# Attention normalisation moved from VectorE to ScalarE, VectorE step reordered, and the expert-bias matmuls moved behind the first hidden projection

A Trainium2 kernel in raw Bass, reviewed for correctness before it was run.

## The reference

~~~python
import numpy as np
import jax
import jax.numpy as jnp
def _softmax(x, axis=-1):
    return jax.nn.softmax(x, axis=axis)
def _gelu(x):
    return jax.nn.gelu(x, approximate=True)
def _silu(x):
    return jax.nn.silu(x)
def _sigmoid(x):
    return jax.nn.sigmoid(x)
def _layernorm(x, axis=-1, eps=1e-05):
    m = jnp.mean(x, axis=axis, keepdims=True)
    v = jnp.var(x, axis=axis, keepdims=True)
    return (x - m) / jnp.sqrt(v + eps)
def _scatter_add(tgt, idx, src, axis=0):
    return tgt.at[idx].add(src)
def _segment_sum(src, seg, n):
    return jax.ops.segment_sum(src, seg, n)
kernel_name = 'mk_adj_ffn_d1_adj_r2_af7ca8'
def setup_inputs(seed: int=0):
    np.random.seed(seed)
    _w = jnp.asarray
    def _rec_inputs():
        import jax
        import jax.numpy as jnp
        _gk = jax.random.key(seed)
        x = 7.22e-05 + 1 * jax.random.normal(jax.random.fold_in(_gk, 1), (16, 512, 128), jnp.float32)
        _w = (1.0 + jnp.arange(512, dtype=jnp.float32)) ** (-0.5)
        _w = _w / _w.mean()
        _pij = jnp.clip(0.00390625 * _w[:, None] * _w[None, :], 0.0, 1.0)
        _a = jax.random.uniform(jax.random.fold_in(_gk, 2), (16, 512, 512)) < _pij
        adj = _a.astype(jnp.int32)
        return (x, adj)
    x, adj = _rec_inputs()
    def _L0_gnn_setup():
        import jax, jax.numpy as jnp
        import numpy as np
        B, N, IN_F, OUT_F = (32, 512, 128, 128)
        ALPHA = 0.2
        NEG_INF = -9000000000000000.0
        key = jax.random.key(seed)
        k1, k2, k3, k4 = jax.random.split(key, 4)
        h = jax.random.normal(k1, (B, N, IN_F), dtype=jnp.float32)
        adj = jax.random.randint(k2, (B, N, N), 0, 2, dtype=jnp.int32)
        W = jax.random.normal(k3, (OUT_F, IN_F), dtype=jnp.float32) * 0.05
        a = jax.random.normal(k4, (1, 2 * OUT_F), dtype=jnp.float32) * 0.05
        return {'h': h, 'adj': adj, 'W': W, 'a': a}
    _L0_gnn_all = _L0_gnn_setup()
    _L0_gnn_in = {k: v for k, v in _L0_gnn_all.items() if k in ('W', 'a')}
    del _L0_gnn_all
    def _L0_ffn_setup():
        import math
        import jax, jax.numpy as jnp
        import numpy as np
        CAPACITY_FACTOR = 1.25
        TOP_K = 2
        LN_EPS = 1e-05
        def _layer_norm(x, gamma, beta):
            mu = jnp.mean(x, axis=-1, keepdims=True)
            var = jnp.var(x, axis=-1, keepdims=True)
            return (x - mu) * jax.lax.rsqrt(var + LN_EPS) * gamma + beta
        key = jax.random.key(seed)
        ks = jax.random.split(key, 4)
        B, S, D, F, E = (8, 2048, 128, 256, 8)
        x = jax.random.normal(ks[0], (B, S, D), dtype=jnp.float32)
        Wr = jax.random.normal(ks[1], (D, E), dtype=jnp.float32) / np.sqrt(D)
        br = jnp.zeros((E,), jnp.float32)
        W1 = jax.random.normal(ks[2], (E, D, F), dtype=jnp.float32) / np.sqrt(D)
        b1 = jnp.zeros((E, F), jnp.float32)
        W2 = jax.random.normal(ks[3], (E, F, D), dtype=jnp.float32) / np.sqrt(F)
        b2 = jnp.zeros((E, D), jnp.float32)
        gamma = jnp.ones((D,), jnp.float32)
        beta = jnp.zeros((D,), jnp.float32)
        return {'x': x, 'Wr': Wr, 'br': br, 'W1': W1, 'b1': b1, 'W2': W2, 'b2': b2, 'gamma': gamma, 'beta': beta}
    _L0_ffn_all = _L0_ffn_setup()
    _L0_ffn_in = {k: v for k, v in _L0_ffn_all.items() if k in ('Wr', 'br', 'W1', 'b1', 'W2', 'b2', 'gamma', 'beta')}
    del _L0_ffn_all
    return {'x': x, 'adj': adj, 'L0_gnn_W': _L0_gnn_in['W'], 'L0_gnn_a': _L0_gnn_in['a'], 'L0_ffn_Wr': _L0_ffn_in['Wr'], 'L0_ffn_br': _L0_ffn_in['br'], 'L0_ffn_W1': _L0_ffn_in['W1'], 'L0_ffn_b1': _L0_ffn_in['b1'], 'L0_ffn_W2': _L0_ffn_in['W2'], 'L0_ffn_b2': _L0_ffn_in['b2'], 'L0_ffn_gamma': _L0_ffn_in['gamma'], 'L0_ffn_beta': _L0_ffn_in['beta']}
def reference(x, adj, L0_gnn_W, L0_gnn_a, L0_ffn_Wr, L0_ffn_br, L0_ffn_W1, L0_ffn_b1, L0_ffn_W2, L0_ffn_b2, L0_ffn_gamma, L0_ffn_beta):
    import jax
    import jax.numpy as jnp
    def _L0_gnn_ref(h, adj, W, a):
        import jax, jax.numpy as jnp
        import numpy as np
        B, N, IN_F, OUT_F = (32, 512, 128, 128)
        ALPHA = 0.2
        NEG_INF = -9000000000000000.0
        Wh = jnp.einsum('bni,oi->bno', h, W)
        a1 = a[0, :OUT_F]
        a2 = a[0, OUT_F:]
        si = Wh @ a1
        sj = Wh @ a2
        e = jax.nn.leaky_relu(si[:, :, None] + sj[:, None, :], negative_slope=ALPHA)
        attention = jnp.where(adj > 0, e, NEG_INF)
        attention = jax.nn.softmax(attention, axis=-1)
        h_prime = jnp.einsum('bij,bjo->bio', attention, Wh)
        return jax.nn.elu(h_prime)
    def _L0_ffn_ref(x, Wr, br, W1, b1, W2, b2, gamma, beta):
        import math
        import jax, jax.numpy as jnp
        import numpy as np
        CAPACITY_FACTOR = 1.25
        TOP_K = 2
        LN_EPS = 1e-05
        def _layer_norm(x, gamma, beta):
            mu = jnp.mean(x, axis=-1, keepdims=True)
            var = jnp.var(x, axis=-1, keepdims=True)
            return (x - mu) * jax.lax.rsqrt(var + LN_EPS) * gamma + beta
        B, S, D = x.shape
        E = Wr.shape[1]
        N = B * S
        K = TOP_K
        logits = jnp.mean(x, axis=1) @ Wr + br
        routing_weights = jax.nn.softmax(logits, axis=-1)
        capacity = float(math.ceil(N * CAPACITY_FACTOR / E))
        expected_loads = routing_weights.sum(axis=0) * (N / B)
        scale = jnp.where(expected_loads > capacity, capacity / expected_loads, 1.0)
        routing_weights = jax.nn.softmax(routing_weights * scale, axis=-1)
        rw_tok = jnp.broadcast_to(routing_weights[:, None, :], (B, S, E)).reshape(N, E)
        top_w, top_i = jax.lax.top_k(rw_tok, K)
        top_w = jax.nn.softmax(top_w, axis=-1)
        xf = x.reshape(N, D)
        h = jax.nn.gelu(jnp.einsum('nd,edf->enf', xf, W1) + b1[:, None, :], approximate=False)
        y = jnp.einsum('enf,efd->end', h, W2) + b2[:, None, :]
        w_dense = jnp.zeros((N, E), x.dtype).at[jnp.arange(N)[:, None], top_i].add(top_w)
        out = jnp.einsum('ne,end->nd', w_dense, y).reshape(B, S, D)
        out = _layer_norm(out + x, gamma, beta)
        return out
    x = x + _L0_gnn_ref(_layernorm(x, axis=-1), adj, L0_gnn_W, L0_gnn_a)
    x = x + _L0_ffn_ref(_layernorm(x, axis=-1), L0_ffn_Wr, L0_ffn_br, L0_ffn_W1, L0_ffn_b1, L0_ffn_W2, L0_ffn_b2, L0_ffn_gamma, L0_ffn_beta)
    return x
_drawn_inputs = setup_inputs
def setup_inputs(seed=0):
    import zlib
    import numpy as np
    out = dict(_drawn_inputs(seed))
    spreads = {'L0_ffn_br': (0.0, 0.1),
     'L0_ffn_b1': (0.0, 0.381),
     'L0_ffn_b2': (0.0, 0.28),
     'L0_ffn_gamma': (1.0, 0.2),
     'L0_ffn_beta': (0.0, 0.1)}
    factors = {}
    for name, (base, spread) in spreads.items():
        noise = np.random.default_rng([zlib.crc32(name.encode()), seed]).standard_normal(out[name].shape)
        drawn = base * np.exp(spread * noise) if base else spread * noise
        out[name] = jnp.asarray(drawn.astype(out[name].dtype))
    for name, factor in factors.items():
        out[name] = (out[name] * factor).astype(out[name].dtype)
    return out
~~~

## The kernel before

This version passed the check below.

Parts that the change does not touch are left out, as marked.

~~~python
from contextlib import ExitStack
import concourse.bass as bass
from concourse import mybir
F32 = mybir.dt.float32
BF16 = mybir.dt.bfloat16
I32 = mybir.dt.int32
U32 = mybir.dt.uint32
ALU = mybir.AluOpType
ACT = mybir.ActivationFunctionType
AX_X = mybir.AxisListType.X
P = 128
MASKED = float(2**53)
ALPHA = 0.2
LN_EPS = 1e-5
CAPACITY_FACTOR = 1.25
TOP_K = 2
def batch_at(half, n):
    h = half + n // 2
    return 2 * h + n % 2, h, n % 2
def gat_moe_kernel(nc, x, adj, gnn_w, gnn_a, w_router, b_router, w1, b1, w2, b2, gamma, beta, out):
    B, N, D = x.shape
    E, _, F = w1.shape
    T = N // P
    FC = F // P
    KC = TOP_K * FC
    WHX = D + 2
    BANK = 512
# ... lines 28 to 32 left out
    with ExitStack() as ctx:
        def sb(name, shape, dt=F32):
            return ctx.enter_context(nc.sbuf_tensor(name, shape, dt))
        def psum(name, shape, dt=F32):
            return ctx.enter_context(nc.psum_tensor(name, shape, dt))
        def sem(name):
            return ctx.enter_context(nc.semaphore(name))
# ... lines 40 to 129 left out
        r2_ps = banks[:, 1, :]
        b2_ps = banks[:, 4:8, :].rearrange("p b (u d) -> p (b u) d", d=D)
        hid_ps = [banks[:, i, :] for i in range(4)]
        y_ps = [banks[:, 4, :], banks[:, 5, :]]
# ... lines 134 to 149 left out
        s_xn = sem("xn_ready")
        s_xt_ps = sem("xn_transposed")
        s_xt = sem("xnt_ready")
        s_wh_ps = sem("wh_in_psum")
        s_wh = sem("whx_ready")
        s_dst = sem("dst_in_psum")
        s_mask = sem("mask_ready")
        s_md = sem("masked_dst_ready")
        s_dch = sem("vector_chain")
        s_shift = sem("shifts_ready")
        s_leaky = sem("leaky_ready")
        s_logit = sem("logit_ready")
        s_lt = sem("logits_transposed")
        s_prob = sem("probs_ready")
        s_av = sem("attended")
        s_hatt = sem("h_att_ready")
        s_hexp = sem("h_exp_ready")
        s_x1 = sem("x1_ready")
        s_bn2 = sem("bn2_stats")
        s_mv2 = sem("mean_var2")
        s_x2 = sem("x2_ready")
        s_x1b = sem("x1b_ready")
        s_x2t_ps = sem("x2_transposed")
        s_x2t = sem("x2t_ready")
        s_x2k = [sem("x2_kept0"), sem("x2_kept1")]
        s_rps = sem("router_psum")
        s_rdve = sem("router_vector")
        s_ract = sem("router_scalar")
        s_idx = sem("expert_row_ready")
        s_b2mix = sem("b2_mix_ready")
        s_w1 = [sem("w1_loaded0"), sem("w1_loaded1")]
# ... lines 181 to 192 left out
        s_store = [sem("out_stored0"), sem("out_stored1")]
        def pipeline(engine, step, first, last, lead, lag):
            lo = first + lead + (first + lead) % 2
            hi = last - lag + 1
            hi -= hi % 2
            for i in range(first, lo):
# ... lines 199 to 209 left out
        FIRST, LAST = -2, B + 1
        LEAD, LAG = 6, 4
# ... lines 212 to 215 left out
        def _(sp):
# ... lines 217 to 234 left out
            load_adj(0, 1)
            sp.dma_start(beta_less_one[:], beta.rearrange("(a d) -> a d", a=1).to_broadcast([P, D])).then_inc(s_gb, 16)
            sp.dma_start(gamma_bc[:], gamma.rearrange("(a d) -> a d", a=1).to_broadcast([P, D])).then_inc(s_gb, 16)
            sp.dma_start(wr_sb[:], w_router).then_inc(s_rw, 16)
            sp.dma_start(br_sb[:], b_router.rearrange("(a e) -> a e", a=1).to_broadcast([B, E])).then_inc(s_rw, 16)
            sp.dma_start(b1_sb[:], b1).then_inc(s_rw, 16)
            sp.dma_start(b2_sb[:], b2).then_inc(s_rw, 16)
            load_x(0, 2)
            load_x(0, 3)
            def step(half, n):
# ... lines 245 to 248 left out
                if in_range(half, n - 2):
                    b, h, par = batch_at(half, n - 2)
                    sp.wait_ge(s_x2, T * b + T)
                    sp.wait_ge(s_x1, 2 * b + 2)
                    waits_met(sp)
                    sp.dma_start(x_all[:, b, :], x2s[par][:]).then_inc(s_x2k[par], 16)
# ... lines 255 to 277 left out
        def _(pool):
# ... lines 279 to 284 left out
            nc.gpsimd.iota(expert_iota[:], pattern=[[1, E]], base=0, channel_multiplier=0,
                           allow_small_or_imprecise_dtypes=True).then_inc(s_const, 1)
            pool.wait_ge(s_const, 3)
            def norm1_scalars(half, n):
# ... lines 289 to 295 left out
                waits_met(pool)
                nc.gpsimd.tensor_scalar(veps1[:], mv1[par][:, :, 1], LN_EPS, 1.0, ALU.add, ALU.mult).then_inc(s_pch1, 1)
                pool.wait_ge(s_pch1, base + 1)
                nc.gpsimd.tensor_tensor(rstd1[par][:], veps1[:], minus_half[:], ALU.pow).then_inc(s_pch1, 1)
                pool.wait_ge(s_pch1, base + 2)
                nc.gpsimd.tensor_tensor(mr1[:], mv1[par][:, :, 0], rstd1[par][:], ALU.mult).then_inc(s_pch1, 1)
                pool.wait_ge(s_pch1, base + 3)
                waits_met(pool)
                nc.gpsimd.tensor_scalar(nb1[par][:], mr1[:], -1.0, 0.0, ALU.mult, ALU.add).then_inc(s_rstd1, 2)
            def norm2(half, n):
                b, h, par = batch_at(half, n)
                base = 3 * b
                if isinstance(half, int) and b == 0:
                    pool.wait_ge(s_gb, 32)
                    nc.gpsimd.tensor_scalar(beta_less_one[:], beta_less_one[:], -1.0, 1.0, ALU.add,
                                            ALU.mult).then_inc(s_const, 1)
                    pool.wait_ge(s_const, 4)
                if not isinstance(half, int) or b >= 1:
# ... lines 314 to 318 left out
                waits_met(pool)
                nc.gpsimd.tensor_scalar(veps2[:], mv2[par][:, :, 1], LN_EPS, 1.0, ALU.add, ALU.mult).then_inc(s_pch2, 1)
                nc.gpsimd.tensor_scalar(nm2[:], mv2[par][:, :, 0], -1.0, 0.0, ALU.mult, ALU.add).then_inc(s_pch2, 1)
                pool.wait_ge(s_pch2, base + 2)
                nc.gpsimd.tensor_tensor(rstd2[:], veps2[:], minus_half[:], ALU.pow).then_inc(s_pch2, 1)
                pool.wait_ge(s_pch2, base + 3)
                waits_met(pool)
                for t in range(T):
                    tile = slice(t * D, (t + 1) * D)
                    nc.gpsimd.tensor_scalar(x2s[par][:, tile], x1s[par][:, tile], nm2[:, t:t + 1], rstd2[:, t:t + 1],
                                            ALU.add, ALU.mult).then_inc(s_x2, 1)
                nc.gpsimd.tensor_tensor(x1b_all[:, b, :].rearrange("p (t d) -> p t d", t=T),
                                        x1s[par][:].rearrange("p (t d) -> p t d", t=T),
                                        beta_less_one[:].unsqueeze(1).to_broadcast([P, T, D]), ALU.add).then_inc(s_x1b, 1)
            def step(half, n):
                if in_range(half, n - 2):
# ... lines 335 to 338 left out
            def step2(half, n):
                if in_range(half, n):
# ... lines 341 to 347 left out
                    nc.gpsimd.tensor_tensor(x2b[par].rearrange("p (t d) -> p t d", t=T),
                                            x_all[:, b, :].rearrange("p (t d) -> p t d", t=T),
                                            b2_mix[:, b, :].unsqueeze(1).to_broadcast([P, T, D]), ALU.add).then_inc(s_x2b, 1)
                if in_range(half, n - 1):
                    b, h, par = batch_at(half, n - 1)
# ... lines 353 to 357 left out
                    waits_met(pool)
                    nc.gpsimd.tensor_scalar(veps3[:], mv3[par][:, :, 1], LN_EPS, 1.0, ALU.add, ALU.mult).then_inc(s_pch3, 1)
                    pool.wait_ge(s_pch3, b + 1)
                    nc.gpsimd.tensor_tensor(rstd3[par][:], veps3[:], minus_half[:], ALU.pow).then_inc(s_rstd3, 1)
            pipeline(pool, step2, 0, B, 4, 2)
        @block.vector
        def _(dve):
            nc.vector.memset(ones[:], 1.0).then_inc(s_dconst, 1)
            for i in range(2):
                nc.vector.memset(whx[i][:], 1.0).then_inc(s_dconst, 1)
            def stats1(half, n):
                b, h, par = batch_at(half, n)
                dve.wait_ge(s_x[par], 16 * h + 16)
# ... lines 371 to 382 left out
            def make_mask(half, n):
                b, h, par = batch_at(half, n)
                dve.wait_ge(s_adj[par], 16 * h + 16)
                if not isinstance(half, int) or b >= 1:
                    dve.wait_ge(s_md, T * b)
                nc.vector.tensor_scalar(mask[:].rearrange("p t (c k) -> p t c k", c=T),
                                        adj_sb[par][:].rearrange("p t (k c) -> p t c k", c=T),
                                        0.0, -MASKED, ALU.is_le, ALU.mult).then_inc(s_mask, 1)
            def masked_max(half, n):
                b, h, par = batch_at(half, n)
                dve.wait_ge(s_mask, b + 1)
                if not isinstance(half, int) or b >= 1:
                    dve.wait_ge(s_logit, T * b)
                    dve.wait_ge(s_leaky, T * b)
                    dve.wait_ge(s_dch, 4 * b)
                dve.wait_ge(s_dst, b + 1)
                waits_met(dve)
                for t in range(T):
                    nc.vector.tensor_tensor_reduce(out=masked_dst[:, t, :], in0=mask[:, t, :], in1=dst_ps, scale=1.0,
                                                   scalar=-3e38, op0=ALU.add, op1=ALU.max,
                                                   accum_out=dst_max[:, t:t + 1]).then_inc(s_md, 1)
            def shifts(half, n):
                b, h, par = batch_at(half, n)
                src = whx[par][:, :, 0]
                dve.wait_ge(s_wh, b + 1)
                dve.wait_ge(s_md, T * b + T)
                nc.vector.tensor_tensor(z_max[:], src, dst_max[:], ALU.add).then_inc(s_dch, 1)
                dve.wait_ge(s_dch, 4 * b + 1)
                nc.vector.scalar_tensor_tensor(out=row_max[:], in0=z_max[:], scalar=ALPHA, in1=z_max[:],
                                               op0=ALU.mult, op1=ALU.max).then_inc(s_dch, 1)
                dve.wait_ge(s_dch, 4 * b + 2)
                nc.vector.tensor_tensor(shift_pos[:], src, row_max[:], ALU.subtract).then_inc(s_dch, 1)
                nc.vector.scalar_tensor_tensor(out=shift_neg[:], in0=src, scalar=ALPHA, in1=row_max[:],
                                               op0=ALU.mult, op1=ALU.subtract).then_inc(s_dch, 1)
            def logits(half, n):
                b, h, par = batch_at(half, n)
                dve.wait_ge(s_dch, 4 * b + 4)
                for t in range(T):
                    dve.wait_ge(s_leaky, T * b + t + 1)
                    if not isinstance(half, int) or b >= 1:
                        dve.wait_ge(s_lt, T * (b - 1) + t + 1)
                    nc.vector.scalar_tensor_tensor(out=logit[:, t, :], in0=masked_dst[:, t, :],
                                                   scalar=shift_pos[:, t:t + 1], in1=leaky[:, t, :],
                                                   op0=ALU.add, op1=ALU.max).then_inc(s_logit, 1)
            def normalize(half, n):
                b, h, par = batch_at(half, n)
                dve.wait_ge(s_av, T * b + T)
                if not isinstance(half, int) or b >= 1:
                    dve.wait_ge(s_hatt, 2 * b)
                    dve.wait_ge(s_hexp, b)
                    dve.wait_ge(s_x1, 2 * b)
                nc.vector.reciprocal(inv_sum[:], av_ps[:, :, D]).then_inc(s_hatt, 1)
                dve.wait_ge(s_hatt, 2 * b + 1)
                nc.vector.tensor_tensor(h_att[:], av_ps[:, :, 0:D], inv_sum[:].unsqueeze(2).to_broadcast([P, T, D]),
                                        ALU.mult).then_inc(s_hatt, 1)
            def residual1(half, n):
                b, h, par = batch_at(half, n)
                dve.wait_ge(s_hatt, 2 * b + 2)
                nc.vector.scalar_tensor_tensor(out=x1_part[:], in0=h_att[:].rearrange("p t d -> p (t d)"), scalar=0.0,
                                               in1=x_all[:, b, :], op0=ALU.max, op1=ALU.add).then_inc(s_x1, 1)
                dve.wait_ge(s_hexp, b + 1)
                dve.wait_ge(s_x1, 2 * b + 1)
                if not isinstance(half, int) or b >= 2:
                    dve.wait_ge(s_x1b, b - 1)
                    dve.wait_ge(s_bn2, T * (b - 1))
                nc.vector.scalar_tensor_tensor(out=x1s[par][:], in0=h_exp[:], scalar=1.0, in1=x1_part[:],
                                               op0=ALU.min, op1=ALU.add).then_inc(s_x1, 1)
            def stats2(half, n):
                b, h, par = batch_at(half, n)
                dve.wait_ge(s_x1, 2 * b + 2)
                if not isinstance(half, int) or b >= 1:
                    dve.wait_ge(s_mv2, T * b)
                if not isinstance(half, int) or b >= 2:
                    dve.wait_ge(s_x2, T * (b - 1))
                for t in range(T):
                    nc.vector.bn_stats(bn2[:, t, :], x1s[par][:, t * D:(t + 1) * D]).then_inc(s_bn2, 1)
            def aggregate2(half, n):
                b, h, par = batch_at(half, n)
                dve.wait_ge(s_bn2, T * b + T)
                waits_met(dve)
                for t in range(T):
                    nc.vector.bn_aggr(mv2[par][:, t, :], bn2[:, t, :]).then_inc(s_mv2, 1)
            def step(half, n):
                if in_range(half, n):
                    masked_max(half, n)
                    shifts(half, n)
                if in_range(half, n - 1):
                    normalize(half, n - 1)
                if in_range(half, n + 1):
                    make_mask(half, n + 1)
                if in_range(half, n):
                    logits(half, n)
                if in_range(half, n - 1):
                    residual1(half, n - 1)
                    stats2(half, n - 1)
                if in_range(half, n + 2):
                    stats1(half, n + 2)
                if in_range(half, n - 1):
                    aggregate2(half, n - 1)
                if in_range(half, n + 2):
                    aggregate1(half, n + 2)
            pipeline(dve, step, FIRST, LAST, LEAD, LAG)
            rc = [0]
            def link(ins):
                rc[0] += 1
                ins.then_inc(s_rdve, 1)
                dve.wait_ge(s_rdve, rc[0])
            def row_softmax(src, dst, s, n_act):
                link(nc.vector.reduce_max(s[:, 0:1], src, AX_X))
                link(nc.vector.tensor_scalar(s[:, 1:2], s[:, 0:1], -1.0, None, ALU.mult))
                dve.wait_ge(s_ract, n_act)
                link(nc.vector.reduce_sum(s[:, 2:3], r_exp[:], AX_X))
                link(nc.vector.reciprocal(s[:, 3:4], s[:, 2:3]))
                link(nc.vector.tensor_scalar(dst, r_exp[:], s[:, 3:4], None, ALU.mult))
            dve.wait_ge(s_rw, 64)
            dve.wait_ge(s_rps, 1)
            link(nc.vector.scalar_tensor_tensor(out=r_logit[:], in0=r_ps[0:B, 0:E], scalar=1.0 / N, in1=br_sb[:],
                                                op0=ALU.mult, op1=ALU.add))
            row_softmax(r_logit[:], r_weight[:], r_s1, 1)
            dve.wait_ge(s_rps, 2)
            link(nc.vector.tensor_scalar(r_scale[:], r2_ps[0:B, 0:E], float(N), None, ALU.mult))
            link(nc.vector.reciprocal(r_scale[:], r_scale[:]))
            link(nc.vector.tensor_scalar(r_scale[:], r_scale[:], capacity, 1.0, ALU.mult, ALU.min))
            link(nc.vector.tensor_tensor(r_scaled[:], r_weight[:], r_scale[:], ALU.mult))
            row_softmax(r_scaled[:], r_weight[:], r_s2, 2)
            link(nc.vector.max(top_val[:], r_weight[:]))
            link(nc.vector.max_index(top_idx[:], top_val[:], r_weight[:]))
            link(nc.vector.tensor_copy(top_idxf[:], top_idx[:]))
            for k in range(TOP_K):
                link(nc.vector.tensor_scalar(idx_diag[:, :, k], ident[0:B, 0:B], top_idxf[:, k:k + 1], None, ALU.mult))
            router_steps["indexed"] = rc[0]
            link(nc.vector.tensor_tensor(top_w[:, 0:1], top_val[:, 1:2], top_val[:, 0:1], ALU.subtract))
            dve.wait_ge(s_rps, 3)
            nc.vector.tensor_copy(expert_row[:], r2_ps[0:1, 0:B * TOP_K]).then_inc(s_idx, 1)
            dve.wait_ge(s_ract, 3)
# ... lines 518 to 526 left out
            router_ready = rc[0]
            dve.wait_ge(s_rps, 4)
            for k in range(TOP_K):
                link(nc.vector.tensor_copy(onehot_t[:, :, k], r_ps[0:E, 16 * k:16 * k + B]))
            link(nc.vector.tensor_copy(w_dense_t[:], r_ps[0:E, 32:32 + B]))
            link(nc.vector.tensor_copy(gate_bc[:], r_ps[:, 64:64 + B * TOP_K]))
            transposed = rc[0]
            dve.wait_ge(s_rps, 5)
            link(nc.vector.tensor_copy(b1_sel[:], r2_ps[:, 64:64 + FC * B * TOP_K].rearrange("p (c n) -> p c n", c=FC)))
            router_steps["ready"], router_steps["transposed"], router_steps["selected"] = router_ready, transposed, rc[0]
            dve.wait_ge(s_rps, 6)
            nc.vector.tensor_copy(b2_mix[:], b2_ps).then_inc(s_b2mix, 1)
            def scale_w2(half, n):
                b, h, par = batch_at(half, n)
# ... lines 541 to 543 left out
                for k in range(TOP_K):
                    nc.vector.tensor_scalar(w2s[par][:, k], w2r[par][:, k], gate_bc[:, bass.ds(b * TOP_K + k, 1)], None,
                                            ALU.mult).then_inc(s_w2, 1)
            def stats3(half, n):
                b, h, par = batch_at(half, n)
                dve.wait_ge(s_y, b + 1)
                dve.wait_ge(s_x2b, b + 1)
                if not isinstance(half, int) or b >= 2:
                    dve.wait_ge(s_zg, T * (b - 1))
                nc.vector.tensor_tensor(zs[par], y_ps[par], x2b[par], ALU.add).then_inc(s_z, 1)
                dve.wait_ge(s_z, b + 1)
                if not isinstance(half, int) or b >= 1:
# ... lines 556 to 564 left out
            def finish(half, n):
# ... lines 566 to 569 left out
                for t in range(T):
                    tile = slice(t * D, (t + 1) * D)
                    nc.vector.scalar_tensor_tensor(out=zg[:, tile], in0=zs[par][:, tile], scalar=mv3[par][:, t, 0:1],
                                                   in1=gamma_bc[:], op0=ALU.subtract, op1=ALU.mult).then_inc(s_zg, 1)
                dve.wait_ge(s_rstd3, b + 1)
                if not isinstance(half, int) or b >= 2:
                    dve.wait_ge(s_store[par], 16 * h)
                for t in range(T):
                    tile = slice(t * D, (t + 1) * D)
                    dve.wait_ge(s_zg, T * b + t + 1)
                    nc.vector.scalar_tensor_tensor(out=out_sb[par][:, tile], in0=zg[:, tile],
                                                   scalar=rstd3[par][:, t:t + 1],
                                                   in1=x1b_all[:, b, t * D:(t + 1) * D], op0=ALU.mult,
                                                   op1=ALU.add).then_inc(s_o, 1)
            dve.wait_ge(s_gb, 32)
            dve.wait_ge(s_x1b, B)
# ... lines 586 to 595 left out
        def _(act):
            act.wait_ge(s_gw, 48)
            nc.scalar.copy(a_dst_wide[:], a_dst[:, 0:1].to_broadcast([P, P])).then_inc(s_prep, 1)
            act.wait_ge(s_prep_ps, 1)
            nc.scalar.copy(wh_weights[:, 0:D + 1], tr_ps[:, 0:D + 1]).then_inc(s_prep, 1)
            nc.scalar.copy(dst_weights[:], dst_ps[:, 0:P]).then_inc(s_prep, 1)
            def norm1(half, n):
                b, h, par = batch_at(half, n)
                act.wait_ge(s_rstd1, 2 * b + 2)
                if not isinstance(half, int) or b >= 1:
                    act.wait_ge(s_xt_ps, b)
                for t in range(T):
                    nc.scalar.activation(xn[:, t, :], x_all[:, b, t * D:(t + 1) * D], ACT.Identity,
                                         bias=nb1[par][:, t:t + 1], scale=rstd1[par][:, t:t + 1]).then_inc(s_xn, 1)
            def copy_xnt(half, n):
                b, h, par = batch_at(half, n)
                act.wait_ge(s_xt_ps, b + 1)
                if not isinstance(half, int) or b >= 1:
                    act.wait_ge(s_dst, b)
                nc.scalar.copy(xnt[:], tr_ps).then_inc(s_xt, 1)
            def copy_wh(half, n):
                b, h, par = batch_at(half, n)
                act.wait_ge(s_wh_ps, b + 1)
                if isinstance(half, int) and b < 2:
                    act.wait_ge(s_dconst, 3)
                if not isinstance(half, int) or b >= 2:
                    act.wait_ge(s_av, T * (b - 1))
                    act.wait_ge(s_dch, 4 * (b - 1))
                nc.scalar.copy(whx[par][:, :, 0:D + 1], wh_ps[:, :, 0:D + 1]).then_inc(s_wh, 1)
            def leaky_part(half, n):
                b, h, par = batch_at(half, n)
                act.wait_ge(s_dch, 4 * b + 4)
                if not isinstance(half, int) or b >= 1:
                    act.wait_ge(s_logit, T * b)
                for t in range(T):
                    nc.scalar.activation(leaky[:, t, :], masked_dst[:, t, :], ACT.Identity,
                                         bias=shift_neg[:, t:t + 1], scale=ALPHA).then_inc(s_leaky, 1)
            def exp_h(half, n):
                b, h, par = batch_at(half, n)
                act.wait_ge(s_hatt, 2 * b + 2)
                if not isinstance(half, int) or b >= 1:
                    act.wait_ge(s_x1, 2 * b)
                nc.scalar.activation(h_exp[:], h_att[:].rearrange("p t d -> p (t d)"), ACT.Exp).then_inc(s_hexp, 1)
            def probs(half, n):
                b, h, par = batch_at(half, n)
                for t in range(T):
                    act.wait_ge(s_lt, T * b + t + 1)
                    if not isinstance(half, int) or b >= 1:
                        act.wait_ge(s_av, T * (b - 1) + t + 1)
                    nc.scalar.activation(prob_t[:, t, :], lt_ps[t % 2], ACT.Exp).then_inc(s_prob, 1)
            def copy_x2t(half, n):
                b, h, par = batch_at(half, n)
                act.wait_ge(s_x2t_ps, b + 1)
                nc.scalar.activation(x2t_all[:, b, :], tr_ps, ACT.Copy,
                                     accum_out=x2_sum[:, bass.ds(b, 1)]).then_inc(s_x2t, 1)
            def step(half, n):
                if in_range(half, n + 1):
                    norm1(half, n + 1)
                    copy_xnt(half, n + 1)
                if in_range(half, n):
                    leaky_part(half, n)
                if in_range(half, n - 1):
                    exp_h(half, n - 1)
                if in_range(half, n + 1):
                    copy_wh(half, n + 1)
                if in_range(half, n):
                    probs(half, n)
                if in_range(half, n - 2):
                    copy_x2t(half, n - 2)
            pipeline(act, step, FIRST, LAST, LEAD, LAG)
            act.wait_ge(s_rdve, 3)
            nc.scalar.activation(r_exp[:], r_logit[:], ACT.Exp, bias=r_s1[:, 1:2]).then_inc(s_ract, 1)
            act.wait_ge(s_rdve, 12)
            nc.scalar.activation(r_exp[:], r_scaled[:], ACT.Exp, bias=r_s2[:, 1:2]).then_inc(s_ract, 1)
            act.wait_ge(s_rdve, router_steps["indexed"] + 1)
            nc.scalar.activation(top_w[:, 1:2], top_w[:, 0:1], ACT.Exp).then_inc(s_ract, 1)
            act.wait_ge(s_ract, 3)
            nc.scalar.activation(r_exp[:], r_logit[:], ACT.Gelu).then_inc(s_ract, 1)
            act.wait_ge(s_rdve, router_steps["selected"])
            def step2(half, n):
                if in_range(half, n):
                    b, h, par = batch_at(half, n)
                    if not isinstance(half, int) or b >= 2:
                        act.wait_ge(s_y, b - 1)
                    for kc in range(KC):
                        k, c = kc // FC, kc % FC
                        act.wait_ge(s_hid_ps, KC * b + kc + 1)
                        nc.scalar.activation(hidden[par][:, kc, :], hid_ps[kc], ACT.Gelu,
                                             bias=b1_sel[:, c, bass.ds(b * TOP_K + k, 1)]).then_inc(s_hid, 1)
                if in_range(half, n - 2):
                    b, h, par = batch_at(half, n - 2)
                    act.wait_ge(s_o, T * b + T)
                    act.dma_start(out_dram[b], out_sb[par].rearrange("p (t d) -> p t d", t=T)).then_inc(s_store[par], 16)
            pipeline(act, step2, 0, B + 1, 4, 2)
            for par in range(2):
                act.wait_ge(s_store[par], 16 * (B // 2))
        @block.tensor
        def _(pe):
# ... lines 694 to 697 left out
            nc.tensor.matmul(tr_ps[:, 0:1], gnn_w_sb[:], a_src[:], start=True, stop=True)
            nc.tensor.matmul(dst_ps[:, 0:P], gnn_w_sb[:], a_dst_wide[:], start=True, stop=True).then_inc(s_prep_ps, 1)
            pe.wait_ge(s_prep, 3)
            def transpose_xn(half, n):
# ... lines 702 to 706 left out
                for t in range(T):
                    pe.wait_ge(s_xn, T * b + t + 1)
                    last = nc.tensor.transpose(tr_ps[:, t * P:(t + 1) * P], xn[:, t, :], ident[:])
                last.then_inc(s_xt_ps, 1)
            def project(half, n):
                b, h, par = batch_at(half, n)
                pe.wait_ge(s_xt, b + 1)
                if not isinstance(half, int) or b >= 1:
                    pe.wait_ge(s_wh, b)
                for t in range(T):
                    last = nc.tensor.matmul(wh_ps[:, t, 0:D + 1], xnt[:, t * P:(t + 1) * P], wh_weights[:],
                                            start=True, stop=True)
                last.then_inc(s_wh_ps, 1)
                if not isinstance(half, int) or b >= 1:
                    pe.wait_ge(s_md, T * b)
                nc.tensor.matmul(dst_ps, dst_weights[:], xnt[:], start=True, stop=True).then_inc(s_dst, 1)
            def transpose_x2(half, n):
                b, h, par = batch_at(half, n)
# ... lines 725 to 731 left out
                for t in range(T):
                    last = nc.tensor.transpose(tr_ps[:, t * P:(t + 1) * P], x2s[par][:, t * D:(t + 1) * D], ident[:])
                last.then_inc(s_x2t_ps, 1)
            def transpose_logits(half, n, t):
                b, h, par = batch_at(half, n)
                pe.wait_ge(s_logit, T * b + t + 1)
                if not isinstance(half, int) or T * b + t >= 2:
                    pe.wait_ge(s_prob, T * b + t - 1)
                for c in range(T):
                    last = nc.tensor.transpose(lt_ps[t % 2][:, c * P:(c + 1) * P], logit[:, t, c * P:(c + 1) * P],
                                               ident[:])
                last.then_inc(s_lt, 1)
            def attend(half, n, t):
                b, h, par = batch_at(half, n)
                pe.wait_ge(s_prob, T * b + t + 1)
                if t == 0:
                    pe.wait_ge(s_wh, b + 1)
                    if not isinstance(half, int) or b >= 1:
                        pe.wait_ge(s_hatt, 2 * b)
                for c in range(T):
                    last = nc.tensor.matmul(av_ps[:, t, 0:D + 1], prob_t[:, t, c * P:(c + 1) * P],
                                            whx[par][:, c, 1:WHX], start=(c == 0), stop=(c == T - 1))
                last.then_inc(s_av, 1)
            def step(half, n):
                if in_range(half, n + 1):
                    transpose_xn(half, n + 1)
                    project(half, n + 1)
                if in_range(half, n):
                    transpose_logits(half, n, 0)
                if in_range(half, n - 2):
                    transpose_x2(half, n - 2)
                if in_range(half, n):
                    for t in range(1, T):
                        transpose_logits(half, n, t)
# ... lines 766 to 769 left out
            pe.wait_ge(s_rw, 64)
            nc.tensor.matmul(r_ps[0:B, 0:E], x2_sum[:], wr_sb[:], start=True, stop=True).then_inc(s_rps, 1)
            pe.wait_ge(s_rdve, 6)
            nc.tensor.matmul(r2_ps[0:B, 0:E], ones[0:B, 0:B], r_weight[:], start=True, stop=True).then_inc(s_rps, 1)
            pe.wait_ge(s_rdve, router_steps["indexed"])
            nc.tensor.matmul(r2_ps[0:1, 0:B * TOP_K], ones[0:B, 0:1], idx_diag[:].rearrange("b c k -> b (c k)"),
                             start=True, stop=True).then_inc(s_rps, 1)
            pe.wait_ge(s_rdve, router_steps["ready"])
            for k in range(TOP_K):
                nc.tensor.transpose(r_ps[0:E, 16 * k:16 * k + B], onehot[:, k, :], ident[0:B, 0:B])
            nc.tensor.transpose(r_ps[0:E, 32:32 + B], w_dense[:], ident[0:B, 0:B])
            nc.tensor.matmul(r_ps[:, 64:64 + B * TOP_K], ones[0:B, :], w_diag[:].rearrange("b c k -> b (c k)"),
                             start=True, stop=True).then_inc(s_rps, 1)
            pe.wait_ge(s_rdve, router_steps["transposed"])
            oh = onehot_t[:].rearrange("e b k -> e (b k)")
            for c in range(FC):
                last = nc.tensor.matmul(r2_ps[:, 64 + c * B * TOP_K:64 + (c + 1) * B * TOP_K],
                                        b1_sb[:, c * P:(c + 1) * P], oh, start=True, stop=True)
            last.then_inc(s_rps, 1)
            pe.wait_ge(s_hatt, 2 * B)
            for b in range(B):
                last = nc.tensor.matmul(b2_ps[:, b, :], w_dense_t[:, b:b + 1].to_broadcast([E, P]), b2_sb[:],
                                        start=True, stop=True)
            last.then_inc(s_rps, 1)
            pe.wait_ge(s_rdve, router_steps["selected"])
            def hidden_part(half, n):
                b, h, par = batch_at(half, n)
                pe.wait_ge(s_w1[par], 32 * h + 32)
                for kc in range(KC):
                    k, c = kc // FC, kc % FC
                    if not isinstance(half, int) or b >= 1:
                        pe.wait_ge(s_hid, KC * (b - 1) + kc + 1)
                    nc.tensor.matmul(hid_ps[kc], w1s[par][:, k, c * P:(c + 1) * P], x2t_all[:, b, :],
                                     start=True, stop=True).then_inc(s_hid_ps, 1)
            def out_part(half, n):
                b, h, par = batch_at(half, n)
                pe.wait_ge(s_hid, KC * b + KC)
                pe.wait_ge(s_w2, TOP_K * b + TOP_K)
                if isinstance(half, int) and b == 0:
                    pe.wait_ge(s_b2mix, 1)
                if not isinstance(half, int) or b >= 2:
                    pe.wait_ge(s_z, b - 1)
                for t in range(T):
                    for kc in range(KC):
                        last = nc.tensor.matmul(y_ps[par][:, t * D:(t + 1) * D], hidden[par][:, kc, t * P:(t + 1) * P],
                                                w2s[par][:, kc // FC, kc % FC, :], start=(kc == 0), stop=(kc == KC - 1))
                last.then_inc(s_y, 1)
            hidden_part(0, 0)
            def step2(half, n):
                if in_range(half, n + 1):
                    hidden_part(half, n + 1)
                if in_range(half, n):
                    out_part(half, n)
            pipeline(pe, step2, 0, B - 1, 4, 2)
_INS = ['x', 'adj', 'L0_gnn_W', 'L0_gnn_a', 'L0_ffn_Wr', 'L0_ffn_br', 'L0_ffn_W1', 'L0_ffn_b1', 'L0_ffn_W2', 'L0_ffn_b2',
        'L0_ffn_gamma', 'L0_ffn_beta']
_OUTS = [((16, 512, 128), 'float32')]
def kernel(**inputs):
    import numpy as _np
    import concourse.bacc as _bacc
    from concourse import mybir as _mybir
    from concourse.bass_utils import run_bass_kernel_spmd as _run
    nc = _bacc.Bacc("TRN2", target_bir_lowering=False, num_devices=1)
    arrays, args = {}, []
    for name in _INS:
        a = _np.ascontiguousarray(inputs[name])
        arrays[f"in_{name}_dram"] = a
        args.append(nc.dram_tensor(f"in_{name}_dram", a.shape, _mybir.dt.from_np(a.dtype), kind="ExternalInput").ap())
    for i, (shape, dtype) in enumerate(_OUTS):
        dt = _mybir.dt.from_np(_np.dtype(dtype))
        args.append(nc.dram_tensor(f"out_{i}_dram", shape, dt, kind="ExternalOutput").ap())
# ... lines 841 to 844 left out
~~~

## The change

The change takes the PSUM-sourced normalising multiply off VectorE, the busy engine of the attention phase. VectorE keeps only the reciprocal of the row sums, and ScalarE scales each 128-column tile of `av_ps` into `h_att` with a per-partition scale. The small dependent row operations are split into `row_bound`, `row_maximum` and `shifts`, with `invert_sums` and `stats1` placed between them to cover their latencies. In the second phase TensorE starts `hidden_part(0, 0)` before the `b2_ps` matmuls, so ScalarE can begin its Gelu work sooner.

~~~diff
--- before.py
+++ after.py
@@ -161,8 +161,9 @@
         s_logit = sem("logit_ready")
         s_lt = sem("logits_transposed")
         s_prob = sem("probs_ready")
         s_av = sem("attended")
+        s_inv = sem("inverse_sums_ready")
         s_hatt = sem("h_att_ready")
         s_hexp = sem("h_exp_ready")
         s_x1 = sem("x1_ready")
         s_bn2 = sem("bn2_stats")
@@ -400,17 +401,21 @@
                 for t in range(T):
                     nc.vector.tensor_tensor_reduce(out=masked_dst[:, t, :], in0=mask[:, t, :], in1=dst_ps, scale=1.0,
                                                    scalar=-3e38, op0=ALU.add, op1=ALU.max,
                                                    accum_out=dst_max[:, t:t + 1]).then_inc(s_md, 1)
-            def shifts(half, n):
-                b, h, par = batch_at(half, n)
-                src = whx[par][:, :, 0]
+            def row_bound(half, n):
+                b, h, par = batch_at(half, n)
                 dve.wait_ge(s_wh, b + 1)
                 dve.wait_ge(s_md, T * b + T)
-                nc.vector.tensor_tensor(z_max[:], src, dst_max[:], ALU.add).then_inc(s_dch, 1)
+                nc.vector.tensor_tensor(z_max[:], whx[par][:, :, 0], dst_max[:], ALU.add).then_inc(s_dch, 1)
+            def row_maximum(half, n):
+                b, h, par = batch_at(half, n)
                 dve.wait_ge(s_dch, 4 * b + 1)
                 nc.vector.scalar_tensor_tensor(out=row_max[:], in0=z_max[:], scalar=ALPHA, in1=z_max[:],
                                                op0=ALU.mult, op1=ALU.max).then_inc(s_dch, 1)
+            def shifts(half, n):
+                b, h, par = batch_at(half, n)
+                src = whx[par][:, :, 0]
                 dve.wait_ge(s_dch, 4 * b + 2)
                 nc.vector.tensor_tensor(shift_pos[:], src, row_max[:], ALU.subtract).then_inc(s_dch, 1)
                 nc.vector.scalar_tensor_tensor(out=shift_neg[:], in0=src, scalar=ALPHA, in1=row_max[:],
                                                op0=ALU.mult, op1=ALU.subtract).then_inc(s_dch, 1)
@@ -423,22 +428,17 @@
                         dve.wait_ge(s_lt, T * (b - 1) + t + 1)
                     nc.vector.scalar_tensor_tensor(out=logit[:, t, :], in0=masked_dst[:, t, :],
                                                    scalar=shift_pos[:, t:t + 1], in1=leaky[:, t, :],
                                                    op0=ALU.add, op1=ALU.max).then_inc(s_logit, 1)
-            def normalize(half, n):
+            def invert_sums(half, n):
                 b, h, par = batch_at(half, n)
                 dve.wait_ge(s_av, T * b + T)
                 if not isinstance(half, int) or b >= 1:
-                    dve.wait_ge(s_hatt, 2 * b)
-                    dve.wait_ge(s_hexp, b)
-                    dve.wait_ge(s_x1, 2 * b)
-                nc.vector.reciprocal(inv_sum[:], av_ps[:, :, D]).then_inc(s_hatt, 1)
-                dve.wait_ge(s_hatt, 2 * b + 1)
-                nc.vector.tensor_tensor(h_att[:], av_ps[:, :, 0:D], inv_sum[:].unsqueeze(2).to_broadcast([P, T, D]),
-                                        ALU.mult).then_inc(s_hatt, 1)
+                    dve.wait_ge(s_hatt, T * b)
+                nc.vector.reciprocal(inv_sum[:], av_ps[:, :, D]).then_inc(s_inv, 1)
             def residual1(half, n):
                 b, h, par = batch_at(half, n)
-                dve.wait_ge(s_hatt, 2 * b + 2)
+                dve.wait_ge(s_hatt, T * b + T)
                 nc.vector.scalar_tensor_tensor(out=x1_part[:], in0=h_att[:].rearrange("p t d -> p (t d)"), scalar=0.0,
                                                in1=x_all[:, b, :], op0=ALU.max, op1=ALU.add).then_inc(s_x1, 1)
                 dve.wait_ge(s_hexp, b + 1)
                 dve.wait_ge(s_x1, 2 * b + 1)
@@ -464,24 +464,28 @@
                     nc.vector.bn_aggr(mv2[par][:, t, :], bn2[:, t, :]).then_inc(s_mv2, 1)
             def step(half, n):
                 if in_range(half, n):
                     masked_max(half, n)
+                    row_bound(half, n)
+                if in_range(half, n - 1):
+                    invert_sums(half, n - 1)
+                if in_range(half, n):
+                    row_maximum(half, n)
+                if in_range(half, n + 2):
+                    stats1(half, n + 2)
+                if in_range(half, n):
                     shifts(half, n)
-                if in_range(half, n - 1):
-                    normalize(half, n - 1)
                 if in_range(half, n + 1):
                     make_mask(half, n + 1)
                 if in_range(half, n):
                     logits(half, n)
                 if in_range(half, n - 1):
                     residual1(half, n - 1)
-                    stats2(half, n - 1)
-                if in_range(half, n + 2):
-                    stats1(half, n + 2)
-                if in_range(half, n - 1):
-                    aggregate2(half, n - 1)
                 if in_range(half, n + 2):
                     aggregate1(half, n + 2)
+                if in_range(half, n - 1):
+                    stats2(half, n - 1)
+                    aggregate2(half, n - 1)
             pipeline(dve, step, FIRST, LAST, LEAD, LAG)
             rc = [0]
             def link(ins):
                 rc[0] += 1
@@ -629,11 +633,20 @@
                     act.wait_ge(s_logit, T * b)
                 for t in range(T):
                     nc.scalar.activation(leaky[:, t, :], masked_dst[:, t, :], ACT.Identity,
                                          bias=shift_neg[:, t:t + 1], scale=ALPHA).then_inc(s_leaky, 1)
+            def normalize(half, n):
+                b, h, par = batch_at(half, n)
+                act.wait_ge(s_inv, b + 1)
+                if not isinstance(half, int) or b >= 1:
+                    act.wait_ge(s_hexp, b)
+                    act.wait_ge(s_x1, 2 * b)
+                for t in range(T):
+                    nc.scalar.activation(h_att[:, t, :], av_ps[:, t, 0:D], ACT.Copy,
+                                         scale=inv_sum[:, t:t + 1]).then_inc(s_hatt, 1)
             def exp_h(half, n):
                 b, h, par = batch_at(half, n)
-                act.wait_ge(s_hatt, 2 * b + 2)
+                act.wait_ge(s_hatt, T * b + T)
                 if not isinstance(half, int) or b >= 1:
                     act.wait_ge(s_x1, 2 * b)
                 nc.scalar.activation(h_exp[:], h_att[:].rearrange("p t d -> p (t d)"), ACT.Exp).then_inc(s_hexp, 1)
             def probs(half, n):
@@ -651,8 +664,10 @@
             def step(half, n):
                 if in_range(half, n + 1):
                     norm1(half, n + 1)
                     copy_xnt(half, n + 1)
+                if in_range(half, n - 1):
+                    normalize(half, n - 1)
                 if in_range(half, n):
                     leaky_part(half, n)
                 if in_range(half, n - 1):
                     exp_h(half, n - 1)
@@ -746,9 +761,9 @@
                 pe.wait_ge(s_prob, T * b + t + 1)
                 if t == 0:
                     pe.wait_ge(s_wh, b + 1)
                     if not isinstance(half, int) or b >= 1:
-                        pe.wait_ge(s_hatt, 2 * b)
+                        pe.wait_ge(s_hatt, T * b)
                 for c in range(T):
                     last = nc.tensor.matmul(av_ps[:, t, 0:D + 1], prob_t[:, t, c * P:(c + 1) * P],
                                             whx[par][:, c, 1:WHX], start=(c == 0), stop=(c == T - 1))
                 last.then_inc(s_av, 1)
@@ -785,13 +800,8 @@
             for c in range(FC):
                 last = nc.tensor.matmul(r2_ps[:, 64 + c * B * TOP_K:64 + (c + 1) * B * TOP_K],
                                         b1_sb[:, c * P:(c + 1) * P], oh, start=True, stop=True)
             last.then_inc(s_rps, 1)
-            pe.wait_ge(s_hatt, 2 * B)
-            for b in range(B):
-                last = nc.tensor.matmul(b2_ps[:, b, :], w_dense_t[:, b:b + 1].to_broadcast([E, P]), b2_sb[:],
-                                        start=True, stop=True)
-            last.then_inc(s_rps, 1)
             pe.wait_ge(s_rdve, router_steps["selected"])
             def hidden_part(half, n):
                 b, h, par = batch_at(half, n)
                 pe.wait_ge(s_w1[par], 32 * h + 32)
@@ -814,8 +824,13 @@
                         last = nc.tensor.matmul(y_ps[par][:, t * D:(t + 1) * D], hidden[par][:, kc, t * P:(t + 1) * P],
                                                 w2s[par][:, kc // FC, kc % FC, :], start=(kc == 0), stop=(kc == KC - 1))
                 last.then_inc(s_y, 1)
             hidden_part(0, 0)
+            pe.wait_ge(s_hatt, T * B)
+            for b in range(B):
+                last = nc.tensor.matmul(b2_ps[:, b, :], w_dense_t[:, b:b + 1].to_broadcast([E, P]), b2_sb[:],
+                                        start=True, stop=True)
+            last.then_inc(s_rps, 1)
             def step2(half, n):
                 if in_range(half, n + 1):
                     hidden_part(half, n + 1)
                 if in_range(half, n):
~~~

## The check

The check is the build for the chip, then a run in the instruction-level simulator with its race detector on. The run must end, and the outputs must be finite and agree with the reference within bounds. The ways it can end:

A. it passes
B. a data race: two accesses to the same memory (SBUF, PSUM or DRAM) that nothing orders, a PSUM bank conflict among them
C. a semaphore race: a wait that different increments can meet, or an increment or clear that is not ordered with a wait and can change what the wait sees
D. deadlock or hang: instructions wait on each other for ever, whether the build finds the cycle, the simulator stops, or the run times out
E. NaN or inf turns up in an output or on the way
F. wrong values: finite, but they differ from the reference by more than the check allows
G. a read of memory that was never written or still holds another tile's data, or an access out of bounds
H. the build refuses the kernel: no space, an operand or instruction that the hardware rules do not allow, or a check of the builder such as low-precision accumulation
I. the chip stops the program with an error

## The review, before the run

**`s_hatt` renumbering.** ScalarE now adds T per batch, where VectorE added 2.
- Every visible wait follows: `residual1` and `exp_h` wait `T * b + T`, `attend` and `invert_sums` wait `T * b`, and the b2 block waits `T * B` = 64. Sixteen batches of four give 64.
- Only ScalarE increments it, in program order.
- A stale count in an omitted line cannot be excluded, but none is visible.

**`s_inv` and `inv_sum`.**
- VectorE adds one per batch, and ScalarE waits `b + 1` before it reads `inv_sum[:, t:t + 1]`.
- The next write waits `s_hatt >= T * b`, after all four scale reads.
- The next increment also needs `s_av`, hence `attend`, hence that same `s_hatt`. No wait can be met by a foreign increment.

**`av_ps` banks.**
- PE writes, VectorE reads the sums, then ScalarE reads the tiles after `s_inv`.
- PE rewrites only after `pe.wait_ge(s_hatt, T * b)`, which carries the VectorE read transitively. The two readers never overlap.

**`h_att`.**
- ScalarE writes it; `residual1` and `exp_h` read it behind the full count.
- Rewriting waits `s_hexp >= b` and `s_x1 >= 2 * b`, which cover both readers of batch b-1.

**`x1_part`.** The old VectorE wait on `s_x1` is gone from `normalize`. `stats2(b - 1)` still waits `2 * (b - 1) + 2 = 2b` on VectorE, and `s_hatt` carries the same fact from ScalarE. The reuse stays ordered.

**Split row operations.**
- `s_dch` still counts 1, 2, then 4 per batch, and no other operation touches it.
- `masked_max` waits `4 * b` before `dst_max` and `z_max` are reused. Its `s_leaky` and `s_logit` waits guard `shift_neg` and `shift_pos`.

**Deadlock, step n.**
- ScalarE `normalize(n-1)` needs `invert_sums(n-1)`. That needs `masked_max(n)` and `row_bound(n)`, fed by `project(n)` and `copy_wh(n)` from step n-1, and `attend(n-1, 3)`, also from step n-1.
- `leaky_part(n)` needs `shifts(n)`, now behind `stats1(n+2)`. The prologue loads x up to batch 3 and adj up to batch 1. That makes `load_x(n+2)` a companion of `load_adj(n)`, which should not wait on masks beyond batch n-2.
- `attend(n, 0)` needs `normalize(n-1)`, which precedes `probs(n)` on ScalarE.
- `aggregate1(n+2)` ahead of `aggregate2(n-1)` suits the Pool order: `norm2` of that batch runs a step later.
- At n=1, `normalize(0)` follows `norm1(2)`, whose statistics finish in VectorE step 0. No cycle found.

**b2 block after `hidden_part(0, 0)`.**
- The hidden matmuls write banks 0–3, which held `r2_ps` (bank 1) and probably `r_ps`. The retained wait on `router_steps["selected"]` follows the last VectorE reads of both.
- That wait also implies the end of the attention phase through `residual1`, so the later `s_hatt` wait exposes nothing.
- `b2_ps` uses banks 4–7 while ScalarE reads 0–3. `out_part` 0 still waits `s_b2mix` before writing bank 4.
- `hidden_part(0, 0)` waits only for the w1 load and the router. That load should depend on `s_idx`, not on `s_b2mix`; its code is omitted. The sixth `s_rps` increment still arrives, so VectorE proceeds.

**Operands and numerics.**
- `ACT.Copy` is already used with `accum_out`. The Trainium skill's "ScalarE: Activation LUTs" page allows a `[128,1]` pointer scale. ScalarE may read fp32 PSUM.
- Shapes are `[P, 128]` on both sides, and all of `h_att` is written before it is read. The product is the same as before.

**Loops.** With `FIRST` -2 and `LEAD` 6 the dynamic loop covers n = 4 to 13, so every `b >= 1` and `b >= 2` guard is legitimately taken there.

The place that deserves the least trust is the new `normalize` on ScalarE: its pointer-scaled Copy, and every count that depends on its four increments. The SP load order for the earlier `stats1` and for w1 comes next.

A 0.86, B 0.04, C 0.02, D 0.03, E 0.005, F 0.015, G 0.005, H 0.02, I 0.005

Forecast: A

## The result

The version passed the check.

## Which parts matter

Each of these was run through the same check:

- the change without its part at lines 789 to 818 (from `pe.wait_ge(s_hatt, 2 * B)`) of the kernel before: passed the check

## Why

The version passed. The riskiest places hold for the following reasons.

**Counts of `s_hatt`.** ScalarE now adds one per tile, so T = 4 per batch and 64 over sixteen batches. `residual1` and `exp_h` wait `T * b + T`; `attend` and `invert_sums` wait `T * b`. A leftover `2 * b + 2` in `residual1` would be met at batch 15 by the tiles of earlier batches, while VectorE reads all of `h_att` (not run).

**`av_ps` and `inv_sum`.** VectorE reads the sums and signals `s_inv`. ScalarE starts its tiles after `act.wait_ge(s_inv, b + 1)`, so the two engines read the PSUM data one after the other. The next `attend` overwrites it after `pe.wait_ge(s_hatt, T * b)`. The next reciprocal passes `dve.wait_ge(s_hatt, T * b)`, so `inv_sum` is not replaced under the scale reads.

**`h_att` and `x1_part`.** `normalize` waits `s_hexp` at `b` and `s_x1` at `2 * b`, covering both readers of the previous `h_att`. `x1_part` lost the direct wait in the old VectorE `normalize`. It stays ordered because `stats2` of the previous batch waits for both of that batch's `s_x1` increments, earlier in VectorE's order.

**Engine order in step n.**
- On VectorE, `row_bound(n)` and `invert_sums(n-1)` stand before `shifts(n)`, `logits(n)` and `residual1(n-1)`.
- On ScalarE, `normalize(n-1)` stands before `leaky_part(n)`, `exp_h(n-1)`, `copy_wh(n+1)` and `probs(n)`.
- `normalize(n-1)` waits for `invert_sums(n-1)`. Ahead of that, `row_bound(n)` needs `copy_wh(n)`, which ScalarE issues in step n-1.
- `leaky_part(n)` waits for `shifts(n)`, `logits(n)` for `leaky_part(n)`, and `residual1(n-1)` for `exp_h(n-1)`. Each holder can be reached in its own engine's order.

Two slips would close a cycle; neither was run. With `invert_sums(n-1)` after `logits(n)`, VectorE would wait in `logits(n)` for `leaky_part(n)`, while ScalarE stood before it in `normalize(n-1)`, waiting for `s_inv`. With `normalize` after `exp_h` on ScalarE, `exp_h` would wait for increments behind it on its own engine.

**The moved b2 block.** `hidden_part(0, 0)` writes banks 0 to 3, and bank 1 is `r2_ps`. The last VectorE read of `r2_ps` is the `b1_sel` copy, the step counted by `router_steps["selected"]`. The wait on that count stayed in front of `hidden_part(0, 0)`. Moving it down with the block would have left nothing visible on PE to order the bank 1 write after that copy (not run). `b2_ps` occupies banks 4 to 7, and `out_part` waits `s_b2mix` before its first write to bank 4.

The run with the part at lines 789 to 818 left out also passed. It kept the b2 block in its old place with `pe.wait_ge(s_hatt, 2 * B)`, a wait for 32 when ScalarE supplies 64. So the exact count there does not carry correctness. The earlier wait on `router_steps["transposed"]` already implies the full 64: those VectorE steps follow the whole attention pipeline, whose last `residual1` waits `s_hatt` at 64. The move itself is therefore not needed for the pass.

**Not settled.** The SP load code, the bodies of `stats1` and `aggregate1`, and the placement of `av_ps` and `r_ps` are not printed, or not in full. The passing run covers them, but no line shows why. No timing is shown, so whether the change is faster is open.

## On a chip

The pass does not show that the change is faster on a chip, and no chip run is shown. The Trainium skill's "PSUM — Partial Sum Buffer" page says that VectorE and ScalarE reading one bank and quadrant together raise an error even when both only read. The code keeps the two `av_ps` readers apart through `s_inv`, so by the code no such overlap should arise between these two; what else lies in those banks is not printed.

## The review in hindsight

The review was right. What decided it was following the renumbered `s_hatt` to each wait and then checking engine order: "`attend(n, 0)` needs `normalize(n-1)`, which precedes `probs(n)` on ScalarE". It also saw that the `selected` wait "implies the end of the attention phase through `residual1`, so the later `s_hatt` wait exposes nothing". The part-out run supports the same reasoning: it passed with a wait for only 32 of 64, behind the `transposed` wait.

One small gap is real. The deadlock list stops at "No cycle found" without writing down the whole chain from `residual1(n-1)` through `exp_h(n-1)` and `leaky_part(n)` back to `shifts(n)`, of which it gives the last link, nor that `invert_sums(n-1)` must stand before `logits(n)` on VectorE. The printed step orders close both.

## What to carry to other kernels

When an operation moves to another engine and its increments per trip change, recompute every wait on that semaphore. Then place each new waiter and its holder in the code order of both engines. When a block moves past a write that reuses PSUM banks, check which wait protects that reuse and that this wait stayed in front of the write. A wait whose count looks important may be covered by an earlier one: here a run with half the count also passed.
